# A change to a kernel

A Trainium2 kernel in Tile for eight cores. Each change is traced through the code before it is run; then its result is given, and at the end why.

## The inputs

From the reference program:

~~~python
kernel_name = 'mk_hybrid_d1_jaxref_r8_314518'
~~~

The reference program's inputs, by name, type and shape, before any split over the cores:

~~~text
L0_attn_a_x: bfloat16 [1, 2048, 128]
L0_attn_a_W_K: bfloat16 [16, 64, 128]
L0_attn_a_W_Q: bfloat16 [16, 64, 128]
L0_attn_a_W_V: bfloat16 [16, 64, 128]
L0_attn_a_W_O: bfloat16 [128, 1024]
L0_attn_b_w_qkv: bfloat16 [384, 128]
L0_attn_b_b_qkv: bfloat16 [384]
L0_attn_b_w_out: bfloat16 [128, 128]
L0_attn_b_b_out: bfloat16 [128]
L0_ffn_w_red: bfloat16 [128, 16]
L0_ffn_wg: bfloat16 [8, 16]
L0_ffn_w1: bfloat16 [8, 128, 512]
L0_ffn_b1: bfloat16 [8, 512]
L0_ffn_w2: bfloat16 [8, 512, 128]
L0_ffn_b2: bfloat16 [8, 128]
~~~

## The kernel

This version passes the check below.

~~~python
from contextlib import ExitStack
import concourse.bass as bass
from concourse import mybir
from concourse.kernels.custom_comms.mesh import (
    tile_mesh_allgather_device,
    tile_mesh_alltoall_device,
)
F32 = mybir.dt.float32
BF = mybir.dt.bfloat16
U32 = mybir.dt.uint32
AF = mybir.ActivationFunctionType
ALU = mybir.AluOpType
AX = mybir.AxisListType
CORES = ("core_a", "core_b", "hbm")
GROUPS = [list(range(8))]
def input_shard_spec():
    return {
        "L0_attn_a_W_K": (CORES, None, None),
        "L0_attn_a_W_Q": (CORES, None, None),
        "L0_attn_a_W_V": (CORES, None, None),
    }
def kernel(tc, ins, outs):
    with ExitStack() as ctx:
        _build(ctx, tc, ins, outs)
H = mybir.dt.float16
I32 = mybir.dt.int32
ET = mybir.EngineType
PLAN = """
n a:h a:gelu n n a:y13 c:pa2 a:sel0 c:pa3 a:sel1 c:pow a:pow c:xn a:xn c:tr a:tr c:xb a:xb c:lg a:qkv a:E c:gate b
a:pst c:h2 a:st c:y0 a:S0 c:y1 a a:S1 c:y2 a a:S2 c:y3 a a:S3 c:pow a c:xn a:prefix c:tr a c:xb a:pc2
c:qkv a:cx c:E a:pct c:pst a:cxT c:st a:pob c:S0 a:pow a:xn c c:S2 a:tr c a c:prefix a:gate
"""
S4_SAFE = (75.0 / 16.0) ** 4
def _build(ctx, tc, ins, outs):
    nc = tc.nc
    out = outs[0]
    x = ins["L0_attn_a_x"]
    sb = ctx.enter_context(tc.tile_pool(name="sb", bufs=1))
    wk = ctx.enter_context(tc.tile_pool(name="wk", bufs=3))
    psS = ctx.enter_context(tc.tile_pool(name="psS", bufs=2, space=bass.MemoryType.PSUM))
    psZ = ctx.enter_context(tc.tile_pool(name="psZ", bufs=2, space=bass.MemoryType.PSUM))
    psM = ctx.enter_context(tc.tile_pool(name="psM", bufs=1, space=bass.MemoryType.PSUM))
    psD = ctx.enter_context(tc.tile_pool(name="psD", bufs=1, space=bass.MemoryType.PSUM))
    def s_tile(nm, dt=F32):
        return psS.tile([128, 2, 512 if dt == F32 else 1024], dt, tag="s", name=nm)
    def z_tile(nm):
        return [psZ.tile([128, 512], F32, tag="z", name=f"{nm}_{h}") for h in range(2)]
    def m_tile(nm, dt=F32):
        return psM.tile([128, 512 if dt == F32 else 1024], dt, tag="m", name=nm)
    def d_tile(nm, dt=F32):
        return psD.tile([128, 512 if dt == F32 else 1024], dt, tag="d", name=nm)
    mm = nc.tensor.matmul
    tr = nc.tensor.transpose
    V = nc.vector
    stt = nc.vector.scalar_tensor_tensor
    nc.scalar.preload_act_table_set("natural_log_exp_and_others")
    xs = sb.tile([128, 16, 128], BF, name="xs")
    xv = x[0, :, :].rearrange("(j b p) d -> j p b d", j=4, p=128)
    wqkv_a = sb.tile([128, 3, 128], BF, name="wqkv_a")
    load = nc.sync.dma_start
    load(out=xs[:, 0:4, :], in_=xv[0])
    for i, nm in enumerate(("L0_attn_a_W_Q", "L0_attn_a_W_K", "L0_attn_a_W_V")):
        load(out=wqkv_a[:, i, :], in_=ins[nm].rearrange("h e d -> (h e) d"))
    for j in range(1, 4):
        load(out=xs[:, 4 * j : 4 * j + 4, :], in_=xv[j])
    wo = sb.tile([128, 8, 128], BF, name="wo")
    load(out=wo[:], in_=ins["L0_attn_a_W_O"].rearrange("m (c f) -> m c f", c=8))
    wred = sb.tile([128, 16], BF, name="wred")
    load(out=wred[:], in_=ins["L0_ffn_w_red"][:, :])
    wg = sb.tile([8, 16], BF, name="wg")
    load(out=wg[:], in_=ins["L0_ffn_wg"][:, :])
    w1r = sb.tile([128, 8, 512], BF, name="w1r")
    w1b = sb.tile([128, 8, 512], BF, name="w1b")
    w2 = sb.tile([128, 8, 4, 128], BF, name="w2")
    w1d, w2d = ins["L0_ffn_w1"], ins["L0_ffn_w2"]
    load(out=w1r[0:1, :, :], in_=ins["L0_ffn_b1"][:, :].unsqueeze(0))
    for hf in range(2):
        es = slice(4 * hf, 4 * hf + 4)
        load(out=w1r[1:128, es, :], in_=w1d[es, 1:128, :].rearrange("e d f -> d e f"))
        load(out=w1b[1:128, es, :], in_=w1d[es, 0, :].partition_broadcast(127))
    pid_sp = nc.sync.partition_id()
    xo = sb.tile([128, 2, 128], BF, name="xo")
    for j in range(4):
        load(out=xo[64 * (j % 2) : 64 * (j % 2) + 64, j // 2, :],
             in_=x[0, bass.ds(pid_sp * 64 + 512 * j, 64), :])
    for e in range(8):
        load(out=w2[:, e], in_=w2d[e].rearrange("(k p) d -> p k d", p=128))
    b2r = sb.tile([128, 1024], BF, name="b2r")
    wl = sb.tile([128, 3, 128], BF, name="wl")
    load(out=wl[:], in_=ins["L0_attn_b_w_qkv"].rearrange("(c o) d -> o c d", c=3))
    bl = sb.tile([128, 3], BF, name="bl")
    load(out=bl[:], in_=ins["L0_attn_b_b_qkv"].rearrange("(c o) -> o c", c=3))
    wob = sb.tile([128, 128], BF, name="wob")
    load(out=wob[:], in_=ins["L0_attn_b_w_out"][:, :])
    bob = sb.tile([128, 128], BF, name="bob")
    load(out=bob[:], in_=ins["L0_attn_b_b_out"][:].partition_broadcast(128))
    wz = sb.tile([128, 512], BF, name="wz")
    V.memset(wz[:], 0.0)
    idf = sb.tile([128, 128], F32, name="idf")
    V.memset(idf[:], 0.0)
    nc.gpsimd.affine_select(out=idf[:], in_=idf[:], compare_op=ALU.not_equal, fill=1.0, base=0,
                            pattern=[[-1, 128]], channel_multiplier=1)
    idb = sb.tile([128, 128], BF, name="idb")
    idh = sb.tile([128, 128], H, name="idh")
    epsc = sb.tile([128, 1], F32, name="epsc")
    V.memset(epsc[:], 1e-5)
    mhalf = sb.tile([128, 8], F32, name="mhalf")
    V.memset(mhalf[:], -0.5)
    neg1 = sb.tile([128, 1], F32, name="neg1")
    V.memset(neg1[:], -1.0)
    e8 = sb.tile([128, 8], F32, name="e8")
    V.memset(e8[:], 2.718281828459045)
    V.memset(b2r[:], 0.0)
    zsm = sb.tile([128, 32], BF, name="zsm")
    V.memset(zsm[:], 0.0)
    load(out=w1b[0:1, :, :], in_=zsm[:])
    onesf = sb.tile([128, 128], F32, name="onesf")
    V.memset(onesf[:], 1.0)
    caus = sb.tile([128, 2, 128], BF, name="caus")
    V.memset(caus[:], 1.0)
    nc.gpsimd.affine_select(out=caus[:], in_=caus[:], compare_op=ALU.is_ge, fill=0.0, base=0,
                            pattern=[[0, 2], [1, 128]], channel_multiplier=-1)
    VV = sb.tile([128, 16, 2, 65], H, name="VV")
    nc.gpsimd.memset(VV[:, :, :, 64:65], 1.0)
    wT = sb.tile([128, 3, 128], BF, name="wT")
    xT = sb.tile([128, 2048], H, name="xT")
    QT = sb.tile([128, 2048], H, name="QT")
    KT = sb.tile([128, 2048], H, name="KT")
    def prep_stats(js):
        n = 4 * len(js)
        nm = "".join(map(str, js))
        st = wk.tile([128, n, 6], F32, tag=f"st{n}", name=f"st{nm}_{len(recv)}")
        s = wk.tile([128, 4, n], F32, tag=f"lns{n}", name=f"lns{nm}_{len(recv)}")
        r = wk.tile([128, 2, n], F32, tag=f"lnr{n}", name=f"lnr{nm}_{len(recv)}")
        d, v = s[:, 0, :], s[:, 1, :]
        def bn(k):
            V.bn_stats(out=st[:, k, :], in_=xs[:, 4 * js[0] + k, :])
        def small(fast):
            V.tensor_sub(d, st[:, :, 1], st[:, :, 4])
            V.tensor_add(v, st[:, :, 2], st[:, :, 5])
            V.tensor_add(s[:, 3, :], st[:, :, 1], st[:, :, 4])
            stt(out=d, in0=d, scalar=32.0, in1=d, op0=ALU.mult, op1=ALU.mult)
            V.tensor_add(v, v, d)
            if fast:
                nc.scalar.activation(s[:, 2, :], v, AF.Ln, scale=1.0 / 128, bias=epsc[:])
                nc.scalar.activation(r[:, 0, :], s[:, 2, :], AF.Exp, scale=-0.5)
            else:
                V.tensor_scalar(out=s[:, 2, :], in0=v, scalar1=1.0 / 128, scalar2=1e-5, op0=ALU.mult, op1=ALU.add)
                nc.gpsimd.tensor_tensor(out=r[:, 0, :], in0=s[:, 2, :], in1=mhalf[:, 0:n], op=ALU.pow)
        def nmr():
            stt(out=r[:, 1, :], in0=s[:, 3, :], scalar=-0.5, in1=r[:, 0, :], op0=ALU.mult, op1=ALU.mult)
        return r, bn, small, nmr
    def prep_apply(j, r, k0, engs):
        xn = wk.tile([128, 4, 128], H, tag="xn", name=f"xn{j}_{len(recv)}")
        for b in range(4):
            if engs[b] is nc.scalar:
                nc.scalar.activation(xn[:, b, :], xs[:, 4 * j + b, :], AF.Identity, scale=r[:, 0, k0 + b : k0 + b + 1],
                                     bias=r[:, 1, k0 + b : k0 + b + 1])
            else:
                engs[b].tensor_scalar(out=xn[:, b, :], in0=xs[:, 4 * j + b, :], scalar1=r[:, 0, k0 + b : k0 + b + 1],
                                      scalar2=r[:, 1, k0 + b : k0 + b + 1], op0=ALU.mult, op1=ALU.add)
        return xn
    def prep_xT(j, xn, mk):
        pt = mk(f"pt{j}_{len(recv)}", H)
        for b in range(4):
            tr(pt[:, 128 * b : 128 * b + 128], xn[:, b, :], idh[:])
        yield
        V.tensor_copy(xT[:, 512 * j : 512 * j + 512], pt[:, 0:512])
    def prep_qk(j, i, dst, mk, copies):
        cs = slice(512 * j, 512 * j + 512)
        pq = mk(f"pqk{j}_{i}_{len(recv)}")
        mm(pq[:], wT[:, i, :], xT[:, cs], start=True, stop=True)
        yield
        for eng, lo, hi in copies:
            (eng.copy if eng is nc.scalar else eng.tensor_copy)(dst[:, 512 * j + lo : 512 * j + hi], pq[:, lo:hi])
    def prep_v(j, mk):
        pv = mk(f"pv{j}_{len(recv)}")
        for b in range(4):
            mm(pv[:, 128 * b : 128 * b + 128], xT[:, 512 * j + 128 * b : 512 * j + 128 * b + 128], wT[:, 2, :],
               start=True, stop=True, skip_group_check=True)
        yield
        V.tensor_copy(VV[:, 4 * j : 4 * j + 4, :, 0:64], pv[:].rearrange("p (b h e) -> p b h e", b=4, h=2))
    def run(gen):
        try:
            while True:
                next(gen)
        except StopIteration as e:
            return e.value
    def s1_tile(nm, dt=F32):
        return s_tile(nm, dt)[:, 0, :]
    def prep(j, mk):
        r, bn, small, nmr = prep_stats((j,))
        for k in range(4):
            bn(k)
        small(True)
        nmr()
        run(prep_xT(j, prep_apply(j, r, 0, [V] * 4), mk))
        run(prep_qk(j, 0, QT, mk, [(V, 0, 512)]))
        run(prep_qk(j, 1, KT, mk, [(V, 0, 512)]))
        run(prep_v(j, mk))
    recv = []
    send = [sb.tile([128, 512], H, name=f"send{j}") for j in range(4)]
    def slow_attention(send2):
        for j in range(4):
            prep(j, m_tile)
        pcm = m_tile("pcm", BF)
        tr(pcm[:, 0:128], caus[:, 0, :], idb[:])
        cneg = sb.tile([128, 128], F32, name="cneg")
        V.tensor_scalar(out=cneg[:], in0=pcm[:, 0:128], scalar1=-1.0, scalar2=1e30, op0=ALU.add, op1=ALU.mult)
        for j in range(4):
            zn = wk.tile([128, 4, 2, 64], H, tag="zn", bufs=2, name=f"szn{j}")
            for q4 in range(4):
                qb = 4 * j + q4
                for h in range(2):
                    hr_ = slice(64 * h, 64 * h + 64)
                    S = wk.tile([128, 2048], F32, tag="sS", bufs=1, name=f"sS{qb}_{h}")
                    for kc in range(0, qb + 1, 4):
                        w = 128 * min(4, qb + 1 - kc)
                        ps = m_tile(f"sps{qb}_{h}_{kc}")
                        mm(ps[:, 0:w], QT[hr_, 128 * qb : 128 * qb + 128], KT[hr_, 128 * kc : 128 * kc + w],
                           start=True, stop=True)
                        V.tensor_copy(S[:, 128 * kc : 128 * kc + w], ps[:, 0:w])
                    n = 128 * (qb + 1)
                    V.tensor_add(S[:, n - 128 : n], S[:, n - 128 : n], cneg[:])
                    mxs = wk.tile([128, 3], F32, tag="mxs", name=f"smx{qb}_{h}")
                    V.tensor_reduce(out=mxs[:, 0:1], in_=S[:, 0:n], axis=AX.X, op=ALU.max)
                    V.tensor_scalar(out=mxs[:, 1:2], in0=mxs[:, 0:1], scalar1=-0.125, scalar2=None, op0=ALU.mult)
                    P = wk.tile([128, 2048], BF, tag="sP", bufs=1, name=f"sP{qb}_{h}")
                    nc.scalar.activation(P[:, 0:n], S[:, 0:n], AF.Exp, scale=0.125, bias=mxs[:, 1:2],
                                         accum_out=mxs[:, 2:3])
                    zz = d_tile(f"szz{qb}_{h}")
                    for kb in range(qb + 1):
                        pp = m_tile(f"spp{qb}_{h}_{kb}", BF)
                        tr(pp[:, 0:128], P[:, 128 * kb : 128 * kb + 128], idb[:])
                        PT = wk.tile([128, 128], BF, tag="sPT", bufs=2, name=f"sPT{qb}_{h}_{kb}")
                        V.tensor_copy(PT[:], pp[:, 0:128])
                        mm(zz[:, 0:64], PT[:], VV[:, kb, h, 0:64], start=(kb == 0), stop=(kb == qb))
                    V.reciprocal(mxs[:, 0:1], mxs[:, 2:3])
                    V.tensor_scalar(out=zn[:, q4, h, :], in0=zz[:, 0:64], scalar1=mxs[:, 0:1], scalar2=None,
                                    op0=ALU.mult)
            pz = m_tile(f"spz{j}", H)
            for q4 in range(4):
                tr(pz[:, 128 * q4 : 128 * q4 + 128], zn[:, q4].rearrange("p h e -> p (h e)"), idh[:])
            V.tensor_copy(send2[j][:], pz[:, 0:512])
    def exchange(j, src, stream):
        rv = sb.tile([128, 8, 64], H, name="recv" + stream)
        tile_mesh_alltoall_device(tc, rv[:], src[:].rearrange("p (s t) -> p s t", s=8),
                                  replica_groups=GROUPS, stream=stream)
        recv.append(rv)
    ZW = 80
    off = (0, ZW - 65)
    vflat = VV[:].rearrange("p k h e -> p k (h e)")
    units = [(j, kb) for j in range(4) for kb in range(4 * j + 4)]
    Ss, Ps, zs, norms = {}, {}, {}, []
    def score(i):
        j, kb = units[i]
        c0 = max(0, kb - 4 * j)
        w = 512 - 128 * c0
        S = Ss[i] = s_tile(f"S{i}")
        for h in range(2):
            mm(S[:, h, 0:w], KT[64 * h : 64 * h + 64, 128 * kb : 128 * kb + 128],
               QT[64 * h : 64 * h + 64, 512 * j + 128 * c0 : 512 * j + 512], start=True, stop=True)
    def soft(i):
        j, kb = units[i]
        c0 = max(0, kb - 4 * j)
        w = 512 - 128 * c0
        P = Ps[i] = wk.tile([128, 2, 512], BF, tag="P", bufs=5, name=f"P{i}")
        nc.scalar.activation(P[:, :, 0:w], Ss.pop(i)[:, :, 0:w], AF.Exp, scale=0.125)
        if kb >= 4 * j:
            V.tensor_mul(P[:, :, 0:128], P[:, :, 0:128], caus[:])
    def values(i):
        j, kb = units[i]
        c0 = max(0, kb - 4 * j)
        if kb == 0:
            zs[j] = z_tile(f"z{j}")
        z, P = zs[j], Ps.pop(i)
        for h in range(2):
            for qb in range(c0, 4):
                mm(z[h][:, ZW * qb : ZW * qb + ZW], P[:, h, 128 * (qb - c0) : 128 * (qb - c0) + 128],
                   vflat[:, kb, (130 - ZW) * h : (130 - ZW) * h + ZW], start=(kb == 0 and qb == 0), stop=(kb == 4 * j + qb), skip_group_check=True)
        if kb == 4 * j + 3:
            norms.append(normalise(j))
    def normalise(j):
        zv = [zs[j][h][:, 0 : 4 * ZW].rearrange("p (q e) -> p q e", q=4) for h in range(2)]
        rl = wk.tile([128, 2, 4], F32, tag="rl", name=f"rl{j}")
        zn = wk.tile([128, 4, 2, 64], H, tag="zn", bufs=2, name=f"zn{j}")
        for h in range(2):
            V.reciprocal(rl[:, h, :], zv[h][:, :, off[h] + 64])
            V.tensor_mul(zn[:, :, h, :], zv[h][:, :, off[h] : off[h] + 64],
                         rl[:, h, :].unsqueeze(2).to_broadcast([128, 4, 64]))
        yield
        pz = m_tile(f"pz{j}", H)
        for qb in range(4):
            tr(pz[:, 128 * qb : 128 * qb + 128], zn[:, qb].rearrange("p h e -> p (h e)"), idh[:])
        yield
        V.tensor_copy(send[j][:], pz[:, 0:512])
        exchange(j, send[j], f"a{j}")
    def step(gens):
        while gens:
            try:
                return next(gens[0])
            except StopIteration:
                gens.pop(0)
        return 1
    badi = sb.tile([128, 1], I32, name="badi")
    def flag_g():
        Mh = sb.tile([128, 2, 128], BF, name="Mh")
        for h in range(2):
            pm = m_tile(f"pm{h}")
            mm(pm[:, 0:128], wqkv_a[64 * h : 64 * h + 64, 0, :], wqkv_a[64 * h : 64 * h + 64, 1, :], start=True,
               stop=True)
            yield
            V.tensor_copy(Mh[:, h, :], pm[:, 0:128])
            yield 1
        pm2 = m_tile("pm2")
        for h in range(2):
            mm(pm2[:, 128 * h : 128 * h + 128], Mh[:, h, :], Mh[:, h, :], start=True, stop=True,
               skip_group_check=True)
        yield
        sqc = sb.tile([128, 256], F32, name="sqc")
        sqj = sb.tile([128, 2, 128], F32, name="sqj")
        sq4 = sb.tile([128, 2], F32, name="sq4")
        V.tensor_copy(sqc[:], pm2[:, 0:256])
        V.tensor_mul(sqj[:].rearrange("p a b -> p (a b)"), sqc[:], sqc[:])
        V.tensor_reduce(out=sq4[:], in_=sqj[:], axis=AX.X, op=ALU.add)
        yield 1
        pm3 = m_tile("pm3")
        mm(pm3[:, 0:2], onesf[:], sq4[:], start=True, stop=True)
        yield
        badf = sb.tile([128, 2], F32, name="badf")
        badm = sb.tile([128, 1], F32, name="badm")
        V.tensor_scalar(out=badf[:], in0=pm3[:, 0:2], scalar1=S4_SAFE, scalar2=0.0, op0=ALU.is_lt, op1=ALU.is_equal)
        V.tensor_reduce(out=badm[:], in_=badf[:], axis=AX.X, op=ALU.max)
        badg = sb.tile([128, 8, 1], F32, name="badg")
        tile_mesh_allgather_device(tc, badg[:], badm[:], "R p f -> S p R f", replica_groups=GROUPS, stream="bad")
        yield 1
        flags.append(badg)
    flags = []
    c64 = sb.tile([128, 64], H, name="c64")
    nc.gpsimd.memset(c64[:], 1.0)
    for g in range(2):
        nc.gpsimd.affine_select(out=c64[64 * g : 64 * g + 64, :], in_=c64[64 * g : 64 * g + 64, :],
                                compare_op=ALU.is_ge, fill=0.0, base=0,
                                pattern=[[1, 64]], channel_multiplier=-1)
    hm = sb.tile([128, 16], F32, name="hm")
    nc.gpsimd.memset(hm[:], 1.0)
    nc.gpsimd.affine_select(out=hm[:], in_=hm[:], compare_op=ALU.is_ge, fill=0.0, base=0,
                            pattern=[[-8, 16]], channel_multiplier=1)
    nc.gpsimd.affine_select(out=hm[:], in_=hm[:], compare_op=ALU.is_ge, fill=0.0, base=7,
                            pattern=[[8, 16]], channel_multiplier=-1)
    hr = sb.tile([128, 4], F32, name="hr")
    V.tensor_reduce(out=hr[:], in_=hm[:].rearrange("p (g i) -> p i g", i=4), axis=AX.X, op=ALU.add)
    row0 = sb.tile([128, 128], BF, name="row0")
    nc.gpsimd.memset(row0[:], 0.0)
    nc.gpsimd.memset(row0[0:1, :], 1.0)
    iota8 = sb.tile([128, 8], F32, name="iota8")
    nc.gpsimd.iota(iota8[:], pattern=[[1, 8]], base=0, channel_multiplier=0, allow_small_or_imprecise_dtypes=True)
    W1 = sb.tile([128, 8, 512], H, name="W1")
    def w1_g():
        for e in range(8):
            nc.gpsimd.tensor_tensor(out=W1[:, e, :], in0=w1r[:, e, :], in1=w1b[:, e, :], op=ALU.subtract)
            yield
    load(out=b2r[0:1, :], in_=ins["L0_ffn_b2"].rearrange("e d -> (e d)").unsqueeze(0))
    xnt = {}
    for nm in ("m1b0", "lb0", "m2b0", "m1b1", "lb1", "m2b1"):
        xnt[nm] = sb.tile([128, 128], F32, name="xn_" + nm)
        nc.gpsimd.memset(xnt[nm][:, 0:1], 1.0)
    va2 = []
    for b in range(2):
        va = sb.tile([128, 2, 16, 9], H, name=f"va{b}")
        nc.gpsimd.memset(va[:], 0.0)
        for g in range(2):
            nc.gpsimd.memset(va[64 * g : 64 * g + 64, g, :, 8:9], 1.0)
        va2.append(va)
    before = sb.tile([128, 8, 8], F32, name="before")
    nc.gpsimd.memset(before[:], 1.0)
    nc.gpsimd.affine_select(out=before[:], in_=before[:], compare_op=ALU.is_gt, fill=0.0, base=0,
                            pattern=[[1, 8], [-1, 8]], channel_multiplier=0)
    Wm = sb.tile([128, 2, 9, 2], F32, name="Wm")
    pid_pool = nc.gpsimd.partition_id()
    nc.gpsimd.memset(Wm[:], 0.0)
    nc.gpsimd.memset(Wm[:, 1, 0:8, 0:1], 1.0)
    nc.gpsimd.memset(Wm[:, :, 8:9, 0:1], 1.0)
    for g in range(2):
        nc.gpsimd.tensor_copy(Wm[:, g, 0:8, g], before[:, bass.ds(pid_pool, 1), :].rearrange("p o c -> p (o c)"))
    sta = [sb.tile([128, 9, 18], F32, name=f"sta{b}") for b in range(2)]
    for b in range(2):
        nc.gpsimd.memset(sta[b][:, 8, :], 0.0)
    woT = sb.tile([128, 8, 128], BF, name="woT")
    G = sb.tile([128, 8], F32, name="G")
    wlT = sb.tile([128, 4, 128], H, name="wlT")
    def out_w():
        for hf in range(2):
            po = m_tile(f"po{hf}", BF)
            for c in range(4):
                tr(po[:, 128 * c : 128 * c + 128], wo[:, 4 * hf + c, :], idb[:])
            yield
            V.tensor_copy(woT[:, 4 * hf : 4 * hf + 4, :].rearrange("p a b -> p (a b)"), po[:, 0:512])
            yield 1
    def gate_w():
        wgf = sb.tile([8, 16], F32, name="wgf")
        sq = sb.tile([8, 16], F32, name="sq")
        nw = sb.tile([8, 2], F32, name="nw")
        V.tensor_copy(wgf[:], wg[:])
        V.tensor_mul(sq[:], wgf[:], wgf[:])
        V.tensor_reduce(out=nw[:, 0:1], in_=sq[:], axis=AX.X, op=ALU.add)
        V.tensor_scalar_max(nw[:, 0:1], nw[:, 0:1], 1e-8)
        nc.gpsimd.tensor_tensor(out=nw[:, 1:2], in0=nw[:, 0:1], in1=mhalf[0:8, 0:1], op=ALU.pow)
        yield 1
        pg = m_tile("pg", BF)
        tr(pg[0:16, 0:128], wred[:], idb[:])
        yield
        wredT = sb.tile([16, 128], F32, name="wredT")
        V.tensor_copy(wredT[:], pg[0:16, 0:128])
        yield 1
        wredC = sb.tile([16, 128], F32, name="wredC")
        V.tensor_scalar(out=wredC[:], in0=wredT[:], scalar1=wredT[:, 0:1], scalar2=None, op0=ALU.subtract)
        V.tensor_scalar(out=wgf[:], in0=wgf[:], scalar1=nw[:, 1:2], scalar2=None, op0=ALU.mult)
        yield 1
        pg2 = m_tile("pg2")
        tr(pg2[0:16, 0:8], wgf[:], idf[0:8, 0:8])
        yield
        wgT = sb.tile([16, 8], F32, name="wgT")
        V.tensor_copy(wgT[:], pg2[0:16, 0:8])
        yield 1
        pg3 = m_tile("pg3")
        mm(pg3[:, 0:8], wredC[:], wgT[:], start=True, stop=True)
        yield
        V.tensor_copy(G[:], pg3[:, 0:8])
        yield 1
    def lin_w(mk):
        wl2 = sb.tile([128, 3, 128], H, name="wl2")
        wlc = sb.tile([128, 3], F32, name="wlc")
        V.tensor_copy(wlc[:], wl[:, :, 0])
        for c in range(3):
            V.tensor_scalar(out=wl2[:, c, :], in0=wl[:, c, :], scalar1=wlc[:, c : c + 1], scalar2=None,
                            op0=ALU.subtract)
        V.tensor_scalar_add(wl2[:, 0:2, 0], bl[:, 0:2], 1.0)
        V.tensor_copy(wl2[:, 2:3, 0], bl[:, 2:3])
        wobh = sb.tile([128, 128], H, name="wobh")
        V.tensor_copy(wobh[:], wob[:])
        yield
        pl = mk("pl", H)
        for c in range(3):
            tr(pl[:, 128 * c : 128 * c + 128], wl2[:, c, :], idh[:])
        tr(pl[:, 384:512], wobh[:], idh[:])
        yield
        V.tensor_copy(wlT[:].rearrange("p a b -> p (a b)"), pl[:, 0:512])
        yield
    pfx = ""
    def out_proj(b, mk):
        pa = mk(pfx + f"pa{b}")
        for j in (2 * b, 2 * b + 1):
            p0 = 64 * (j % 2)
            for c in range(8):
                mm(pa[p0 : p0 + 64, 0:128], recv[j][:, c, :], woT[:, c, :], start=(c == 0), stop=(c == 7),
                   skip_group_check=True)
            yield "pa%d" % j
        x1 = sb.tile([128, 128], F32, name=pfx + f"x1_{b}")
        V.tensor_add(x1[:], pa[:, 0:128], xo[:, b, :])
        return x1[:]
    def norm(src, nm, mk):
        xn = xnt[nm[-4:] if nm[-4:] in xnt else nm[-3:]]
        st = wk.tile([128, 6], F32, tag="st1", name=pfx + nm + "st")
        ag = wk.tile([128, 4], F32, tag="ag1", name=pfx + nm + "ag")
        V.bn_stats(out=st[:], in_=src)
        V.bn_aggr(out=ag[:, 0:2], in_=st[:])
        V.tensor_scalar_add(ag[:, 2:3], ag[:, 1:2], 1e-5)
        nc.gpsimd.tensor_tensor(out=ag[:, 3:4], in0=ag[:, 2:3], in1=mhalf[:, 0:1], op=ALU.pow)
        yield "pow"
        V.tensor_scalar(out=xn[:, 1:128], in0=src[:, 1:128], scalar1=ag[:, 0:1], scalar2=ag[:, 3:4],
                        op0=ALU.subtract, op1=ALU.mult)
        yield "xn"
        t = mk(nm + "xT")
        tr(t[:, 0:128], xn[:], idf[:])
        yield "tr"
        xb = wk.tile([128, 128], H, tag="xb" + nm[-2:], name=pfx + nm + "xb")
        V.tensor_copy(xb[:], t[:, 0:128])
        return t, xb
    def gate(t, nm, copy):
        xf = wk.tile([128, 128], F32, tag="xf", name=pfx + nm + "xf")
        copy(xf[:], t[:, 0:128])
        yield
        lg = t[:, 128:136]
        mm(lg, xf[:], G[:], start=True, stop=True, skip_group_check=True)
        mx = wk.tile([128, 8], F32, tag="mx", name=pfx + nm + "mx")
        ix = wk.tile([128, 8], U32, tag="ix", name=pfx + nm + "ix")
        u = wk.tile([128, 8], F32, tag="u", name=pfx + nm + "u")
        eu = wk.tile([128, 8], F32, tag="eu", name=pfx + nm + "eu")
        sm = wk.tile([128, 3], F32, tag="sm", name=pfx + nm + "sm")
        g = wk.tile([128, 8], F32, tag="g", name=pfx + nm + "g")
        oh = wk.tile([128, 8], H, tag="oh", name=pfx + nm + "oh")
        yield
        V.max(out=mx[:], in_=lg)
        V.tensor_scalar(out=u[:], in0=lg, scalar1=mx[:, 0:1], scalar2=None, op0=ALU.subtract)
        nc.gpsimd.tensor_tensor(out=eu[:], in0=e8[:], in1=u[:], op=ALU.pow)
        V.max_index(out=ix[:], in_max=mx[:], in_values=lg)
        V.tensor_copy(sm[:, 0:1], ix[:, 0:1])
        V.tensor_scalar(out=oh[:], in0=iota8[:], scalar1=sm[:, 0:1], scalar2=None, op0=ALU.is_equal)
        def weights():
            V.tensor_reduce(out=sm[:, 1:2], in_=eu[:], axis=AX.X, op=ALU.add)
            V.reciprocal(sm[:, 2:3], sm[:, 1:2])
            V.tensor_scalar(out=g[:], in0=oh[:], scalar1=sm[:, 2:3], scalar2=None, op0=ALU.mult)
            return g
        return oh, weights
    def moe_masked(src, nm, mk, dst, mk2=None):
        t, xb = yield from norm(src, nm, mk)
        oh, weights = yield from gate(t, nm, V.tensor_copy)
        yield "gate"
        xm = sb.tile([128, 8, 128], H, name=pfx + nm + "xm")
        for hf in range(2):
            bc = mk(f"{nm}bc{hf}")
            for i in range(4):
                e = 4 * hf + i
                mm(bc[:, 128 * i : 128 * i + 128], oh[:, e : e + 1].to_broadcast([128, 128]), idh[:],
                   start=True, stop=True, skip_group_check=True)
            yield
            V.tensor_mul(xm[:, 4 * hf : 4 * hf + 4, :], bc[:].rearrange("p (e t) -> p e t", e=4),
                         xb[:].unsqueeze(1).to_broadcast([128, 4, 128]))
            yield
        g = weights()
        hp = mk(nm + "h")
        for f in range(4):
            for e in range(8):
                mm(hp[:, 128 * f : 128 * f + 128], W1[:, e, 128 * f : 128 * f + 128], xm[:, e, :],
                   start=(f == 0 and e == 0), stop=(e == 7), skip_group_check=True)
            yield "h" if f == 3 else None
        hs = wk.tile([128, 512], H, tag="hm", bufs=1, name=pfx + nm + "hs")
        nc.scalar.activation(hs[:], hp[:], AF.Gelu)
        yield "gelu"
        halves = [sb.tile([128, 128], F32, name=f"{pfx}{nm}half{i}") for i in range(2)]
        accs = [src, None]
        both = mk2(nm + "y") if mk2 else None
        ys = []
        def experts(eg):
            y = both[:, eg, :] if both is not None else mk(f"{nm}y{eg}")[:]
            ys.append(y)
            mm(y, row0[:], b2r[:, 512 * eg : 512 * eg + 512], start=True, stop=False, skip_group_check=True)
            for f in range(4):
                mm(y.rearrange("p (e d) -> p e d", e=4), hs[:, 128 * f : 128 * f + 128],
                   w2[:, 4 * eg : 4 * eg + 4, f, :], start=False, stop=(f == 3), skip_group_check=True)
                if f % 2:
                    yield "y%d%d" % (eg, f)
        def select(eg):
            for i in range(4):
                e = 4 * eg + i
                yi, ge, k = ys[eg][:, 128 * i : 128 * i + 128], g[:, e : e + 1], i % 2
                if accs[k] is None:
                    V.tensor_scalar(out=halves[k][:], in0=yi, scalar1=ge, scalar2=None, op0=ALU.mult)
                else:
                    stt(out=halves[k][:], in0=yi, scalar=ge, in1=accs[k], op0=ALU.mult, op1=ALU.add)
                accs[k] = halves[k][:]
            return "sel%d" % eg
        yield from experts(0)
        if both is not None:
            yield from experts(1)
        yield select(0)
        if both is None:
            yield from experts(1)
        yield select(1)
        if dst is None:
            dst = sb.tile([128, 128], F32, name=f"{pfx}{nm}o")[:]
        V.tensor_add(dst, accs[0], accs[1])
        return dst
    def moe_dense(src, nm, mk, dst):
        t, xb = yield from norm(src, nm, mk)
        zt = z_tile(nm + "y")
        hps = []
        def hidden(pr):
            hp = s_tile(f"{nm}h{pr}")
            for i in range(2):
                for f in range(4):
                    mm(hp[:, i, 128 * f : 128 * f + 128], W1[:, 2 * pr + i, 128 * f : 128 * f + 128], xb[:],
                       start=True, stop=True, skip_group_check=True)
            hps.append(hp)
        gt = gate(t, nm, nc.scalar.copy)
        next(gt)
        yield "xb"
        hidden(0)
        next(gt)
        yield "lg"
        hidden(1)
        for pr in range(4):
            mm(zt[pr % 2][:, 256 * (pr // 2) : 256 * (pr // 2) + 256], row0[:], b2r[:, 256 * pr : 256 * pr + 256],
               start=(pr < 2), stop=False, skip_group_check=True)
        oh, weights = run(gt)
        yield "gate"
        hss = []
        def act(pr):
            hs = wk.tile([128, 2, 512], H, tag="hd", bufs=4, name=f"{nm}hs{pr}")
            nc.scalar.activation(hs[:], hps[pr][:], AF.Gelu)
            hss.append(hs)
        act(0)
        act(1)
        hidden(2)
        yield "h2"
        act(2)
        g = weights()
        acc = src
        def y(e):
            c = 256 * (e // 4) + 128 * (e % 2)
            return zt[e // 2 % 2][:, c : c + 128]
        def select(pr, acc):
            for e in (2 * pr, 2 * pr + 1):
                if e == 7 and dst is not None:
                    na = dst
                else:
                    na = wk.tile([128, 128], F32, tag="acc" + nm[-2:], name=f"{pfx}{nm}acc{e}")[:]
                stt(out=na, in0=y(e), scalar=g[:, e : e + 1], in1=acc, op0=ALU.mult, op1=ALU.add)
                acc = na
            return acc
        for pr in range(4):
            for e in (2 * pr, 2 * pr + 1):
                for f in range(4):
                    mm(y(e), hss[pr][:, e % 2, 128 * f : 128 * f + 128], w2[:, e, f, :], start=False, stop=(f == 3),
                       skip_group_check=True)
            if pr == 0:
                hidden(3)
                act(3)
            yield "y%d" % pr
            if pr:
                acc = select(pr - 1, acc)
        return select(3, acc)
    def lin_attn(b, x2, mk, mk2, scores):
        nm = f"{pfx}lb{b}"
        t0, xb = yield from norm(x2, nm, mk)
        x2b = sb.tile([128, 128], F32, name=pfx + f"x2b{b}")
        nc.gpsimd.tensor_tensor(out=x2b[:], in0=x2, in1=bob[:], op=ALU.add)
        yield "xb"
        t = mk2(nm + "qkv")
        mm(t[:, 256:512], xb[:], wlT[:, 1:3, :].rearrange("p a b -> p (a b)"), start=True, stop=True,
           skip_group_check=True)
        for c in range(2):
            mm(t[:, 128 * c : 128 * c + 128], wlT[:, c, :], xb[:], start=True, stop=True, skip_group_check=True)
        E = sb.tile([128, 384], F32, name=pfx + nm + "E")
        kt = sb.tile([128, 128], H, name=pfx + nm + "kt")
        qkT = sb.tile([128, 2, 128], H, name=pfx + nm + "qkT")
        va = va2[b]
        yield "qkv"
        nc.scalar.activation(E[:, 256:384], t[:, 256:384], AF.Exp, bias=neg1[:])
        nc.scalar.activation(E[:, 0:256], t[:, 0:256], AF.Exp, bias=neg1[:])
        for g in range(2):
            V.tensor_copy(va[64 * g : 64 * g + 64, g, :, 0:8],
                          t[64 * g : 64 * g + 64, 384:512].rearrange("p (h e) -> p h e", h=16))
        stt(out=kt[:], in0=E[:, 256:384], scalar=1.0, in1=t[:, 256:384], op0=ALU.min, op1=ALU.max)
        stt(out=qkT[:].rearrange("p a b -> p (a b)"), in0=E[:, 0:256], scalar=1.0, in1=t[:, 0:256],
            op0=ALU.min, op1=ALU.max)
        yield "E"
        pst = mk(nm + "pst")
        mm(pst[:, 0:288], kt[:], va[:].rearrange("p g h e -> p (g h e)"), start=True, stop=True)
        yield "pst"
        Qx = sb.tile([128, 4, 128], H, name=pfx + nm + "Qx")
        stm = sb.tile([128, 2, 16, 9], F32, name=pfx + nm + "stm")
        st = sb.tile([128, 2, 9], F32, name=pfx + nm + "st_")
        V.tensor_mul(stm[:], pst[:, 0:288].rearrange("p (g h e) -> p g h e", g=2, h=16),
                     hm[:].unsqueeze(1).unsqueeze(3).to_broadcast([128, 2, 16, 9]))
        V.tensor_reduce(out=st[:], in_=stm[:].rearrange("p g h e -> p g e h"), axis=AX.X, op=ALU.add)
        tile_mesh_allgather_device(tc, sta[b][:, 0:8, :], st[:].rearrange("p g e -> p (g e)"), "R p f -> S p R f",
                                   replica_groups=GROUPS, stream=pfx + f"st{b}")
        for i in range(4):
            V.tensor_scalar(out=Qx[:, i, :], in0=qkT[:, 0, :], scalar1=hr[:, i : i + 1], scalar2=None, op0=ALU.mult)
        yield "st"
        A = sb.tile([128, 16, 64], BF, name=pfx + nm + "A")
        for rgs, view in scores(nm):
            if rgs[0]:
                yield
            for k, rg in enumerate(rgs):
                gs = slice(32 * rg, 32 * rg + 32)
                for par in range(2):
                    ts = slice(64 * par, 64 * par + 64)
                    mm(view[64 * par : 64 * par + 64, k, 0:256], qkT[gs, 1, ts], Qx[gs, :, ts],
                       start=True, stop=True, skip_group_check=True, tile_position=(32 * rg, 64 * par))
            n = len(rgs)
            yield "S%d" % rgs[0]
            V.tensor_mul(A[:, 4 * rgs[0] : 4 * rgs[0] + 4 * n, :].rearrange("p (k i) t -> p k i t", k=n),
                         view[:, :, 0:256].rearrange("p k (i t) -> p k i t", t=64),
                         c64[:].unsqueeze(1).unsqueeze(1).to_broadcast([128, n, 4, 64]))
        yield
        pc = mk(nm + "pc")
        for par in range(2):
            for h in range(16):
                mm(pc[64 * par : 64 * par + 64, 9 * h : 9 * h + 9], A[:, h, :], va[:, par, h, :],
                   start=(h == 0), stop=False, skip_group_check=True)
        yield "prefix"
        if b:
            carry()
        sw = sb.tile([128, 2, 18, 9], F32, name=pfx + nm + "sw")
        V.tensor_mul(sw[:], sta[b][:].rearrange("p c (g e) -> p (c g) e", g=2).unsqueeze(1)
                     .to_broadcast([128, 2, 18, 9]),
                     Wm[:].rearrange("p a c g -> p a (c g)").unsqueeze(3).to_broadcast([128, 2, 18, 9]))
        pre = sb.tile([128, 2, 9], F32, name=pfx + nm + "pre")
        V.tensor_reduce(out=pre[:], in_=sw[:].rearrange("p a c e -> p a e c"), axis=AX.X, op=ALU.add)
        Sx = sb.tile([128, 2, 16, 9], BF, name=pfx + nm + "Sx")
        V.tensor_mul(Sx[:], pre[:].unsqueeze(2).to_broadcast([128, 2, 16, 9]),
                     hm[:].unsqueeze(1).unsqueeze(3).to_broadcast([128, 2, 16, 9]))
        yield
        for par in range(2):
            mm(pc[64 * par : 64 * par + 64, 0:144], qkT[:, 0, 64 * par : 64 * par + 64],
               Sx[:, par].rearrange("p h e -> p (h e)"), start=False, stop=True, skip_group_check=True)
        yield "pc2"
        den = sb.tile([128, 16], F32, name=pfx + nm + "den")
        rden = sb.tile([128, 16], F32, name=pfx + nm + "rden")
        cx = sb.tile([128, 128], H, name=pfx + nm + "cx")
        pcv = pc[:, 0:144].rearrange("p (h e) -> p h e", e=9)
        V.tensor_scalar_add(den[:], pcv[:, :, 8], 1e-6)
        V.reciprocal(rden[:], den[:])
        V.tensor_mul(cx[:].rearrange("p (h e) -> p h e", h=16), pcv[:, :, 0:8],
                     rden[:].unsqueeze(2).to_broadcast([128, 16, 8]))
        yield "cx"
        pct = mk(nm + "pct", H)
        tr(pct[:, 0:128], cx[:], idh[:])
        yield "pct"
        cxT = sb.tile([128, 128], H, name=pfx + nm + "cxT")
        V.tensor_copy(cxT[:], pct[:, 0:128])
        yield "cxT"
        pob = mk(nm + "pob")
        mm(pob[:, 0:128], cxT[:], wlT[:, 3, :], start=True, stop=True)
        yield "pob"
        x3 = sb.tile([128, 128], F32, name=pfx + nm + "x3")
        V.tensor_add(x3[:], pob[:, 0:128], x2b[:])
        return x3[:]
    def scores_d(nm):
        for rg in range(4):
            t = d_tile(f"{nm}pS{rg}")
            yield (rg,), t[:].unsqueeze(1)
    def scores_s(nm):
        for pr in range(2):
            t = s_tile(f"{nm}pS{pr}")
            yield (2 * pr, 2 * pr + 1), t
    def finish(b, x4):
        fin = sb.tile([128, 8, 128], BF, name=pfx + f"fin{b}")
        tile_mesh_allgather_device(tc, fin[:], x4, "R p f -> S p R f", replica_groups=GROUPS, stream=pfx + f"fin{b}")
        ov = out[0, 1024 * b : 1024 * b + 1024, :].rearrange("(g c t) d -> g t c d", g=2, c=8)
        for g in range(2):
            (nc.scalar if b and g else nc.sync).dma_start(out=ov[g], in_=fin[64 * g : 64 * g + 64])
    def carry():
        V.tensor_reduce(out=sta[1][:, 8, 0:9], in_=sta[0][:].rearrange("p c (g e) -> p e c g", g=2), axis=AX.XY,
                        op=ALU.add)
    x4 = [sb.tile([128, 128], BF, name=f"x4_{b}") for b in range(2)]
    def chain_a():
        yield
        nmr23()
        xn2 = prep_apply(2, r23, 0, [V, V, nc.gpsimd, nc.gpsimd])
        xn3 = prep_apply(3, r23, 4, [nc.gpsimd] * 4)
        yield
        yield
        for j, xn in ((2, xn2), (3, xn3)):
            gens = [prep_xT(j, xn, d_tile), prep_qk(j, 0, QT, d_tile, [(V, 0, 512)]),
                    prep_qk(j, 1, KT, d_tile, [(V, 0, 512)]), prep_v(j, d_tile)]
            for gen in gens[0 : 4 if j == 2 else 3]:
                yield from gen
                yield
        x1 = yield from out_proj(0, d_tile)
        x2 = yield from moe_masked(x1, "m1b0", d_tile, None, s_tile)
        x3 = yield from lin_attn(0, x2, d_tile, d_tile, scores_d)
        x4_ = yield from moe_masked(x3, "m2b0", d_tile, x4[0][:])
        finish(0, x4_)
    def chain_b():
        yield from prep_qk(1, 1, KT, m_tile, [(V, 0, 512)])
        yield 1
        yield from prep_v(1, m_tile)
        yield 1
        for gen in (out_w(), gate_w()):
            yield from gen
        yield from prep_v(3, m_tile)
        yield 1
        for gen in (lin_w(m_tile), flag_g()):
            yield from gen
    def chain_c():
        y1 = yield from out_proj(1, m_tile)
        y2 = yield from moe_dense(y1, "m1b1", m_tile, None)
        y3 = yield from lin_attn(1, y2, m_tile, s1_tile, scores_s)
        y4 = yield from moe_dense(y3, "m2b1", m_tile, x4[1][:])
        finish(1, y4)
    def warm(n):
        t = z_tile(f"warm{len(warms)}")[0]
        warms.append(n)
        for _ in range(n):
            mm(t[:], wz[:, 0:128], wz[:], start=True, stop=True, skip_group_check=True)
    warms = []
    with tc.manual_schedule(engines={ET.PE, ET.Activation, ET.DVE, ET.Pool}):
        warm(8)
        tr_w = m_tile("pw", BF)
        r0, bn0, small0, nmr0 = prep_stats((0,))
        r1, bn1, small1, nmr1 = prep_stats((1,))
        r23, bn23, small23, nmr23 = prep_stats((2, 3))
        for k in range(4):
            bn0(k)
        small0(True)
        V.tensor_copy(idh[:], idf[:])
        V.tensor_copy(idb[:], idf[:])
        for k in range(2):
            bn1(k)
        nmr0()
        for i in range(3):
            tr(tr_w[:, 128 * i : 128 * i + 128], wqkv_a[:, i, :], idb[:])
        xn0 = prep_apply(0, r0, 0, [V, nc.scalar, V, nc.scalar])
        warm(2)
        V.tensor_copy(wT[:].rearrange("p a b -> p (a b)"), tr_w[:, 0:384])
        for k in range(2, 4):
            bn1(k)
        run(prep_xT(0, xn0, d_tile))
        warm(2)
        small1(True)
        run(prep_qk(0, 0, QT, s1_tile, [(nc.scalar, 0, 512)]))
        run(prep_qk(0, 1, KT, s1_tile, [(V, 0, 128), (V, 128, 512)]))
        nmr1()
        warm(2)
        score(0)
        xn1 = prep_apply(1, r1, 0, [V] * 4)
        run(prep_v(0, m_tile))
        warm(1)
        score(1)
        soft(0)
        run(prep_xT(1, xn1, d_tile))
        soft(1)
        warm(1)
        score(2)
        warm(1)
        run(prep_qk(1, 0, QT, m_tile, [(V, 0, 512)]))
        for k in range(4):
            bn23(k)
        soft(2)
        score(3)
        values(0)
        for k in range(4, 8):
            bn23(k)
        soft(3)
        score(4)
        small23(False)
        values(1)
        ca, cb, cw = [chain_a()], [chain_b()], [w1_g()]
        N = len(units)
        todo = [2, 3]
        at = {"a": None, "c": None}
        clean = 1
        for i in range(4, N):
            soft(i)
            todo.append(i)
            if i + 1 < N:
                score(i + 1)
            while len(todo) > 2:
                v = todo.pop(0)
                values(v)
                if units[v][1] == 4 * units[v][0] + 3:
                    step(norms)
                    break
            if norms:
                if clean and i >= 8:
                    step(norms)
                else:
                    clean = step(cb)
            else:
                clean = step(cb)
            if at["a"] != "h":
                at["a"] = step(ca)
            if i >= 5:
                step(cw)
        for v in todo:
            values(v)
        while cb:
            step(cb)
        cc = [chain_c()]
        order = {"a": ca, "c": cc, "n": norms}
        for word in PLAN.split():
            if word[0] == "w":
                warm(int(word[1:]))
            elif word[0] == "b":
                V.tensor_reduce(out=badi[0:1, :], in_=flags[0][0:1].rearrange("p a b -> p (a b)"), axis=AX.X,
                                op=ALU.max)
            elif word[1:]:
                while at[word[0]] != word[2:]:
                    at[word[0]] = step(order[word[0]])
                    assert order[word[0]], word
            else:
                at[word[0]] = step(order[word[0]])
        assert not norms
        while ca or cc:
            step(cc)
            step(ca)
    bad = nc.values_load(badi[0:1, 0:1], engines=[ET.PE, ET.Activation, ET.DVE, ET.Pool, ET.SP], min_val=0, max_val=1)
    with tc.If(bad > 0):
        send2 = [sb.tile([128, 512], H, name=f"slow_send{j}") for j in range(4)]
        slow_attention(send2)
        recv.clear()
        pfx = "slow_"
        for j in range(4):
            exchange(j, send2[j], f"slow_a{j}")
        x3 = run(lin_attn(0, run(moe_masked(run(out_proj(0, d_tile)), "m1b0", d_tile, None)), d_tile, d_tile, scores_d))
        y3 = run(lin_attn(1, run(moe_masked(run(out_proj(1, d_tile)), "m1b1", d_tile, None)), d_tile, d_tile, scores_d))
        for b, v in enumerate((x3, y3)):
            run(moe_masked(v, f"m2b{b}", d_tile, x4[b][:]))
            finish(b, x4[b][:])
~~~

## The check

Each version is built for the chip and then run in the instruction-level simulator with its race detector on. The run must end, and the outputs must be finite and agree with the reference within bounds. A version can fail by a data race, a semaphore race, a deadlock, NaN or inf, wrong values, a read of memory that it has not written, or a refusal by the build. The simulator fills memory that was never written with NaN and refuses most reads of bytes that still belong to an earlier tile. Tile gives a tile its slot at its first write; tiles of one tag take their slots in the order in which the code first writes them, while other ready work may be reordered; a deadlock over slots is found when the kernel is built.

## Change 1, to the kernel above

~~~diff
--- before.py
+++ after.py
@@ -26,9 +26,11 @@
 I32 = mybir.dt.int32
 ET = mybir.EngineType
 PLAN = """
-n a:h a:gelu n n a:y13 c:pa2 a:sel0 c:pa3 a:sel1 c:pow a:pow c:xn a:xn c:tr a:tr c:xb a:xb c:lg a:qkv a:E c:gate b
-a:pst c:h2 a:st c:y0 a:S0 c:y1 a a:S1 c:y2 a a:S2 c:y3 a a:S3 c:pow a c:xn a:prefix c:tr a c:xb a:pc2
-c:qkv a:cx c:E a:pct c:pst a:cxT c:st a:pob c:S0 a:pow a:xn c c:S2 a:tr c a c:prefix a:gate
+n w2 a:gelu n n a:y13 c:pa2 a:sel0 c:pa3 c:pow a:sel1 w7 a:pow c:xn a:xn c:tr a:tr c:xb a:xb c:lg a:qkv a:E c:gate b
+a:pst c:h2 a:st c:y0 a:S0 c:y1 a a:S1 c:y2 a a:S2 c:y3 a a:S3 c:pow a:prefix a:pc2 c:xn
+c:tr a:cx c:xb a:pct c:qkv a:cxT c:E a:pob w1 c:pst a:pow w1 c:st a:xn c:S0 w2 a:tr c w2 c:S2 a:xf w2 c:prefix a:lg c:pc2 a:gate
+w2 c:cx a:bc0 c:pct a:xm0 c:cxT w1 a:bc1 c:pob a:xm1 c:pow a:h0 a:h1 c:xn a:h2 c:tr a:h c:xb a:gelu c:lg a:y03 c:gate a:sel0
+c:h2 a:y13 c:y0 a:sel1
 """
 S4_SAFE = (75.0 / 16.0) ** 4
 def _build(ctx, tc, ins, outs):
@@ -480,7 +482,7 @@
     def gate(t, nm, copy):
         xf = wk.tile([128, 128], F32, tag="xf", name=pfx + nm + "xf")
         copy(xf[:], t[:, 0:128])
-        yield
+        yield "xf"
         lg = t[:, 128:136]
         mm(lg, xf[:], G[:], start=True, stop=True, skip_group_check=True)
         mx = wk.tile([128, 8], F32, tag="mx", name=pfx + nm + "mx")
@@ -490,7 +492,7 @@
         sm = wk.tile([128, 3], F32, tag="sm", name=pfx + nm + "sm")
         g = wk.tile([128, 8], F32, tag="g", name=pfx + nm + "g")
         oh = wk.tile([128, 8], H, tag="oh", name=pfx + nm + "oh")
-        yield
+        yield "lg"
         V.max(out=mx[:], in_=lg)
         V.tensor_scalar(out=u[:], in0=lg, scalar1=mx[:, 0:1], scalar2=None, op0=ALU.subtract)
         nc.gpsimd.tensor_tensor(out=eu[:], in0=e8[:], in1=u[:], op=ALU.pow)
@@ -514,26 +516,25 @@
                 e = 4 * hf + i
                 mm(bc[:, 128 * i : 128 * i + 128], oh[:, e : e + 1].to_broadcast([128, 128]), idh[:],
                    start=True, stop=True, skip_group_check=True)
-            yield
+            yield "bc%d" % hf
             V.tensor_mul(xm[:, 4 * hf : 4 * hf + 4, :], bc[:].rearrange("p (e t) -> p e t", e=4),
                          xb[:].unsqueeze(1).to_broadcast([128, 4, 128]))
-            yield
+            yield "xm%d" % hf
         g = weights()
         hp = mk(nm + "h")
         for f in range(4):
             for e in range(8):
                 mm(hp[:, 128 * f : 128 * f + 128], W1[:, e, 128 * f : 128 * f + 128], xm[:, e, :],
                    start=(f == 0 and e == 0), stop=(e == 7), skip_group_check=True)
-            yield "h" if f == 3 else None
+            yield "h" if f == 3 else "h%d" % f
         hs = wk.tile([128, 512], H, tag="hm", bufs=1, name=pfx + nm + "hs")
         nc.scalar.activation(hs[:], hp[:], AF.Gelu)
         yield "gelu"
         halves = [sb.tile([128, 128], F32, name=f"{pfx}{nm}half{i}") for i in range(2)]
         accs = [src, None]
-        both = mk2(nm + "y") if mk2 else None
         ys = []
         def experts(eg):
-            y = both[:, eg, :] if both is not None else mk(f"{nm}y{eg}")[:]
+            y = mk2(f"{nm}y{eg}")[:, 0, :] if mk2 else mk(f"{nm}y{eg}")[:]
             ys.append(y)
             mm(y, row0[:], b2r[:, 512 * eg : 512 * eg + 512], start=True, stop=False, skip_group_check=True)
             for f in range(4):
@@ -552,10 +553,10 @@
                 accs[k] = halves[k][:]
             return "sel%d" % eg
         yield from experts(0)
-        if both is not None:
+        if mk2:
             yield from experts(1)
         yield select(0)
-        if both is None:
+        if not mk2:
             yield from experts(1)
         yield select(1)
         if dst is None:
@@ -675,15 +676,6 @@
             V.tensor_mul(A[:, 4 * rgs[0] : 4 * rgs[0] + 4 * n, :].rearrange("p (k i) t -> p k i t", k=n),
                          view[:, :, 0:256].rearrange("p k (i t) -> p k i t", t=64),
                          c64[:].unsqueeze(1).unsqueeze(1).to_broadcast([128, n, 4, 64]))
-        yield
-        pc = mk(nm + "pc")
-        for par in range(2):
-            for h in range(16):
-                mm(pc[64 * par : 64 * par + 64, 9 * h : 9 * h + 9], A[:, h, :], va[:, par, h, :],
-                   start=(h == 0), stop=False, skip_group_check=True)
-        yield "prefix"
-        if b:
-            carry()
         sw = sb.tile([128, 2, 18, 9], F32, name=pfx + nm + "sw")
         V.tensor_mul(sw[:], sta[b][:].rearrange("p c (g e) -> p (c g) e", g=2).unsqueeze(1)
                      .to_broadcast([128, 2, 18, 9]),
@@ -693,7 +685,14 @@
         Sx = sb.tile([128, 2, 16, 9], BF, name=pfx + nm + "Sx")
         V.tensor_mul(Sx[:], pre[:].unsqueeze(2).to_broadcast([128, 2, 16, 9]),
                      hm[:].unsqueeze(1).unsqueeze(3).to_broadcast([128, 2, 16, 9]))
-        yield
+        if not b:
+            carry()
+        yield "prefix"
+        pc = mk(nm + "pc")
+        for par in range(2):
+            for h in range(16):
+                mm(pc[64 * par : 64 * par + 64, 9 * h : 9 * h + 9], A[:, h, :], va[:, par, h, :],
+                   start=(h == 0), stop=False, skip_group_check=True)
         for par in range(2):
             mm(pc[64 * par : 64 * par + 64, 0:144], qkT[:, 0, 64 * par : 64 * par + 64],
                Sx[:, par].rearrange("p h e -> p (h e)"), start=False, stop=True, skip_group_check=True)
~~~

### Trace

1. The hunks in order.
 - PLAN: new order string with warm words `w1`, `w2`, `w7` (psZ, tag z) and targets `xf`, `lg`, `bc0`, `xm0`, `h0`, `y03` and so on. The `a:h` word goes.
 - `gate`: two bare yields become `"xf"` and `"lg"`.
 - `moe_masked`: the yields are named. The single `both` s tile becomes one s tile per expert group, `mk2(f"{nm}y{eg}")[:, 0, :]` (psS, tag s, 2 slots of 2 banks).
 - `lin_attn`: `sw`, `pre`, `Sx` move before `pc` (tag d for chain a, m for chain c). `carry()` moves from b=1 to b=0 (`sta[0]`, `sta[1]` row 8). The two bare yields go.

2. Is every PLAN word reachable, so that no generator is exhausted under `assert order[word[0]], word`?
 - Chain a, first MoE (mk2 set): `gelu`, then y01, y03, y11, `y13`, then `sel0`, `sel1`. The PLAN asks gelu, y13, sel0, sel1.
 - `lin_attn(0)`: pow, xn, tr, xb, qkv, E, pst, st, S0, None, S1, None, S2, None, S3, prefix, pc2, cx, pct, cxT, pob. The bare `a` words after S0, S1 and S2 consume the Nones.
 - Second MoE (no mk2): pow, xn, tr, xf, lg, gate, bc0, xm0, bc1, xm1, h0, h1, h2, h, gelu, y01, y03, sel0, y11, y13, sel1. The PLAN ends at sel1, before the final return.
 - Chain c: pa2, pa3, pow, xn, tr, xb, lg, gate, h2, y0 to y3, then pow through st, S0, None, S2, prefix, pc2, cx to pob, then pow through y0. All exist in that order.
 - `moe_dense` discards what `next(gt)` returns, and `run(gt)` still delivers `(oh, weights)`.

3. The in-loop test `if at["a"] != "h"` could stop on a new name. It compares with exactly `"h"`, and `h0` to `h2` differ, so stepping continues as with None. If `h` has not come by the end of the loop, `a:gelu` walks through it.

4. Are there enough `n` words for `assert not norms`? `normalise(3)` is appended by unit 39, which `for v in todo` runs. It needs three steps: z reads, transposes, copy plus exchange. The first line has `n`, then `n n`, making three. The third appends `recv[3]`, before `c:pa3` reads it, and `c:pa2` reads `recv[2]` only.

5. Tag z has two slots, and `zt` of `moe_dense` takes both. Can a warm tile be first written while `zt` is live, so that PE stands behind its own later matmuls?
 - First `w2`: z3's two slots are read by the preceding `n` (reciprocal and `tensor_mul`), so they are released by earlier code.
 - `w7`: chain c stands at `pow`. `zt` is first written by the bias matmuls after `"lg"`, that is, in the `c:gate` word, which comes later.
 - The m1b1 `zt` is last read by `select(3)`, inside the second line's `c:pow`. The next warm follows `a:pob` in the third line, after that.
 - The last warm is `w1` before `a:bc1`. The m2b1 `zt` is written after `c:lg`, later in that line.
 No warm falls inside a `zt` lifetime, and a warm tile ends with its own matmuls.

6. Tag s: m1b0's y0 and y1 take both slots. Their first writes both lie in `a:y13`; the last reads are in sel0 and sel1. The next s writer is `hidden(0)` in `c:lg`, after `a:sel1`. Earlier score tiles were all consumed by `soft`. At m1b0 no other s tile is first written between y0 and sel1. Each y is 512 fp32 columns, one 2 KiB bank, and only `[:, 0, :]` is written and read, so the unwritten second half is never touched.

7. Tag d, one slot, now belongs to chain a alone. In m2b0, t is read last by `max_index` before `gate`; bc0 is read in xm0 before bc1 is written; bc1 in xm1 before hp; hp in gelu before y0; y0 in sel0 before y1. In `lin_attn(0)`, pS3 is read by the `A` multiply before `prefix`, and `pc` is written after it. Tag m after chain b and pz belongs to chain c alone and is equally sequential. This closes.

8. Shared wk tags (`st1`, `ag1`, `xf`, `mx`, `ix`, `u`, `eu`, `sm`, `g`, `oh`, with 3 slots): at most one live tile per chain, two in all. The fourth `g` (m2b1) needs m1b0's `g`, whose last read was sel1 in line 1. Tag `hm` has one slot: m2b0's hs comes long after m1b0's last y matmul. `accb1` is unchanged in order.

9. Moved `pc` group: does accumulation still hold? Each par starts with `start=(h == 0)` on 64 partitions, which covers two quadrants, so the bits of the two pars are separate. The PSUM page of the Trainium skill says the first flag clears bits of the bank over the written quadrants only, and unset columns then overwrite. The closing matmul over columns 0:144 has `start=False` and adds onto set bits. It now simply follows in the same step; `Sx` is written by DVE before it.

10. `carry()` moved. It writes `sta[1][:, 8, 0:9]` from all of `sta[0]`. Who reads it before? The only reader of row 8 of `sta[1]` is `sw` in `lin_attn(1)`, reached at `c:prefix` in the third line; `a:prefix`, with `carry`, is in the second. In b=0 `sw` reads `sta[0]`, not changed by carry. `sta[0]` rows 0:8 come from the st0 gather traced at `a:st`, row 8 from the Pool memset. Columns 9:18 of row 8 keep their zeros.

11. Does carry collide with the st1 gather's incoming writes, now traced after it? The gather targets `sta[1][:, 0:8, :]`, bytes 0 to 575 of each partition; row 8 begins at 8·18·4 = 576. The bytes are disjoint. The memset of row 8 and its overwrite share a tile and are tracked by Tile.

12. DVE now meets the st0 gather at `a:prefix`, ahead of later c work. Is there a cross-core cycle? The gather's inputs (`stm`, `st`) and its call come at `a:st`, earlier in the same order on all eight cores, so nothing behind the stalled `sw` feeds it.

13. Slow path: `lin_attn(0)` runs before `lin_attn(1)`, so `carry` still precedes its reader. `mk2` is None there, and `both` is not referenced anywhere any more.

14. Weighing: no step found an unmet order, slot or read. The riskiest new access is the early `carry` write to `sta[1]` row 8. It is closed by `a:prefix` preceding `c:prefix` and by the gather ending at row 8. The warm tiles among `zt` lifetimes come next, closed by their PLAN positions. What remains uncertain is the internals of the gather helper, which are not printed. The forecast is a pass.

Verdict before the run: it passes the check (chance of passing: 88 in 100).

### Result

The version passed the check.

## Why change 1 passed

A near version deadlocked:

~~~text
concourse.bass_interp.DeadlockException: Deadlock detected!
Tile pz3_1197 (needed by I-1198, InstMatmult from kernel.py::296) is waiting for a slot of tag 'm' of pool 'psM' (bufs=1); all of that tag's slots are held by pa1_1181.
If the tiles on a line above must be live at the same time, raise bufs= for their tag or give some of them another tag.
Core 0, ins I-1199, InstMatmult from kernel.py::296 deadlocked waiting for instruction I-1198, InstMatmult from kernel.py::296 to start in instruction I-1199
Core 0, ins I-1200, InstMatmult from kernel.py::296 deadlocked waiting for instruction I-1199, InstMatmult from kernel.py::296 to start in instruction I-1200
[cut]
~~~

From that version to this one:

~~~diff
--- before.py
+++ after.py
@@ -27,5 +27,5 @@
 ET = mybir.EngineType
 PLAN = """
-n c:pa2 w3 a:gelu n n a:y13 a:sel0 c:pa3 c:pow a:sel1 w7 a:pow c:xn a:xn c:tr a:tr c:xb a:xb c:lg a:qkv a:E c:gate b
+n w2 a:gelu n n a:y13 c:pa2 a:sel0 c:pa3 c:pow a:sel1 w7 a:pow c:xn a:xn c:tr a:tr c:xb a:xb c:lg a:qkv a:E c:gate b
 a:pst c:h2 a:st c:y0 a:S0 c:y1 a a:S1 c:y2 a a:S2 c:y3 a a:S3 c:pow a:prefix a:pc2 c:xn
 c:tr a:cx c:xb a:pct c:qkv a:cxT c:E a:pob w1 c:pst a:pow w1 c:st a:xn c:S0 w2 a:tr c w2 c:S2 a:xf w2 c:prefix a:lg c:pc2 a:gate
~~~

The near version breaks at the single slot of `psM` tag `m`, shared by `pz3` and `pa1`. `out_proj(1, m_tile)` first writes `pa1` in `c:pa2` and releases it only at `V.tensor_add(x1[:], pa[:, 0:128], xo[:, b, :])`, after the `recv[3]` matmuls. `recv[3]` comes from `exchange(3, ...)`, which follows the copy out of `pz3`. So all of `pz3`'s life must precede `pa1`'s first write. The passing first line does that: `n w2 a:gelu n n` runs the z reads, the `pz3` transposes and the copy plus exchange, and `c:pa2` comes later, after `a:y13`.

The near version has `n c:pa2 w3 a:gelu n n`: `c:pa2` stands between the z reads and the transposes. `pz3` then needs the slot that `pa1` holds, while `pa1`'s release needs data that only `pz3` leads to. The message names this pair: `pz3_1197`, needed by I-1198, with the slot held by `pa1_1181`. The slot rule comes from the check's text and the message; the circle comes from the code.

The early `carry()` also holds: it writes row 8 of `sta[1]`, which the gather into `[:, 0:8, :]` does not touch, and `a:prefix` precedes `c:prefix`.

The trace in hindsight. The forecast was right. The deciding order is split between two steps. Step 4 counts three `n` words, but tests `c:pa2` only for `recv`. Step 7 closes tag `m` with "after chain b and pz belongs to chain c alone", which is true here but never checked against the position of `c:pa2`, the one point where the near version deadlocks.

One false phrase, step 1: "The `a:h` word goes". It leaves the first line and stands in the fourth, before `c:xb a:gelu`.

Recounted and correct: three `n` steps, 8·18·4 = 576 bytes, two s slots for y0 and y1, the yield order of both chains. Step 14's doubt about the unprinted gather helper is settled by the simulator pass only for the check, not for the chip.

To carry over. When words of a manual schedule are reordered, check for each one-slot PSUM tag shared by two generators that one tile's last read is issued before the other's first write, above all where the holder's release depends on data the waiter produces.
